# A change to a kernel

A Trainium2 kernel in raw Bass. Each change is traced through the code before it is run; then its result is given, and at the end why.

## The inputs

The reference program's inputs, by name, type and shape:

~~~text
x: float32 [64, 768]
src: int32 [2048]
dst: int32 [2048]
edge_attr_256: float32 [2048, 256]
edge_attr_32: float32 [2048, 32]
node_type_6: int32 [64]
L0_gnn_Wn: float32 [768, 768]
L0_gnn_bn: float32 [768]
L0_gnn_We: float32 [768, 256]
L0_gnn_be: float32 [768]
L0_gnn_W1: float32 [3, 768, 1536]
L0_gnn_b1: float32 [3, 768]
L0_gnn_ln_g: float32 [3, 768]
L0_gnn_ln_b: float32 [3, 768]
L0_gnn_W2: float32 [3, 768, 768]
L0_gnn_b2: float32 [3, 768]
L0_gnn_Wqkv: float32 [2304, 768]
L0_gnn_bqkv: float32 [2304]
L0_gnn_Wo: float32 [768, 768]
L0_gnn_bo: float32 [768]
L0_ffn_slots: float32 [64, 768]
L0_ffn_scale: float32 [64]
L0_ffn_fc1_weight: float32 [64, 768, 48]
L0_ffn_fc1_bias: float32 [64, 48]
L0_ffn_fc2_weight: float32 [64, 48, 768]
L0_ffn_fc2_bias: float32 [64, 768]
L0_ffn_norm_weight: float32 [768]
L1_gnn_W_type: float32 [6, 768, 768]
L1_gnn_b_type: float32 [6, 768]
L1_gnn_msg_W1: float32 [1536, 768]
L1_gnn_msg_b1: float32 [768]
L1_gnn_msg_W2: float32 [768, 768]
L1_gnn_msg_b2: float32 [768]
L1_gnn_edge_W1: float32 [32, 192]
L1_gnn_edge_b1: float32 [192]
L1_gnn_edge_W2: float32 [192, 1]
L1_gnn_edge_b2: float32 [1]
L1_gnn_agg_W1: float32 [768, 768]
L1_gnn_agg_b1: float32 [768]
L1_gnn_agg_W2: float32 [768, 768]
L1_gnn_agg_b2: float32 [768]
L1_gnn_out_W: float32 [768, 768]
L1_gnn_out_b: float32 [768]
L1_gnn_ln_g: float32 [768]
L1_gnn_ln_b: float32 [768]
L1_ffn_enc_w: float32 [768, 64]
L1_ffn_enc_b: float32 [64]
L1_ffn_sw_w: float32 [64, 8]
L1_ffn_sw_b: float32 [8]
L1_ffn_w1: float32 [8, 768, 64]
L1_ffn_b1: float32 [8, 64]
L1_ffn_w2: float32 [8, 64, 768]
L1_ffn_b2: float32 [8, 768]
~~~

## The kernel

This version passes the check below. Parts that the changes do not touch are left out, as marked.

~~~python
import concourse.bass as bass
from concourse import mybir
from contextlib import ExitStack
N = 64
E = 2048
D = 768
HALF = D // 2
P = 128
NI = D // P
NJ = NI // 2
L = 3
DE = 256
DA = 32
H4 = D // 4
HEADS = 8
DH = D // HEADS
HJ = HEADS // 2
F = 48
TYPES = 6
R = 64
X = 8
TE = E // P
NB = N * F // D
SB = N // 32
Q = D // 4
SLOT = 3 * D
RING = 13
EPS = 1e-5
ROW_BE, ROW_BN, ROW_B1, ROW_B2, ROW_BQKV, ROW_BO, ROW_FC1 = 0, 1, 2, 5, 8, 11, 12
ROW_TYPE, ROW_MSG1, ROW_AGG1, ROW_AGG2, ROW_OUT, ROW_FFN1, ROW_EDGE1 = 16, 22, 23, 24, 25, 26, 27
ROW_NORM, ROW_LNG, ROW_LNB, ROW_EDGE2 = 28, 29, 30, 31
ROW_MSG2, ROW_FFN2, ROW_FC2 = 32, 33, 64
C_G, C_B, C_ENCB, C_SCALE = 0, L * NI, 2 * L * NI, 2 * L * NI + 1
COL_PACK = 2 * L * NI + 2
def chunk(i):
    return 3 * (i % 2) + i // 2
def load_order():
    order = [("ef", 0), ("ef", 1), ("We", 0), ("Wn", 0), ("Wn", 1)]
    for l in range(L):
        order += [(f"W1a{l}", 0), (f"W1a{l}", 1), (f"W1b{l}", 0), (f"W1b{l}", 1), (f"W2{l}", 0), (f"W2{l}", 1)]
    order += [(f"W{c}", k) for c in "qkvo" for k in range(2)]
    order += [(f"fc1{b}", k) for b in range(NB) for k in range(2)]
    order += [(f"fc2{b}", k) for b in range(NB) for k in range(2)]
    order += [(f"Wt{t}", k) for t in range(TYPES) for k in range(2)]
    order += [("Wma", 0), ("Wmb", 0), ("Wma", 1), ("Wmb", 1)]
    order += [(w, k) for w in ("Wm2", "Wg1", "Wg2", "Wout", "w1", "w2") for k in range(2)]
    return order
def part_width(name):
    return {"ef": TE // 2 * DE, "We": 2 * D, "w1": 3 * X * R, "w2": 2 * D}.get(name, SLOT)
LOADS = load_order()
LOAD = {part: k for k, part in enumerate(LOADS)}
COMBINES = ["x0", "slots", "l0", "l1", "l2", "f0", "tok", "g1", "go", "f1"]
POWERS = ["x0", "slots", "l0", "l1", "l2", "f0", "tok", "g1", "go", "f1"]
TURNS = ["x0", "edges", "slots", "l0", "l1", "l2", "nodes", "attn", "tok", "xn1", "h", "msg", "agg1", "agg2", "h2", "x3"]
GATES = [2, 4, 6, 8]
CONSTS = ["ident", "mix", "iota", "blocks", "small", "pair", "fills", "slotmask", "probs"]
def build(nc, ins, out):
    fp32, bf16, i32, f32r = mybir.dt.float32, mybir.dt.bfloat16, mybir.dt.int32, mybir.dt.float32r
    ALU, ACT, AX = mybir.AluOpType, mybir.ActivationFunctionType, mybir.AxisListType
    ctx = ExitStack()
    with ctx:
        def sb(name, shape, dt=fp32):
            return ctx.enter_context(nc.sbuf_tensor(name, shape, dt))
        def bank(name):
            return ctx.enter_context(nc.psum_tensor(name, [P, 512], fp32))
        def sem(name):
            return ctx.enter_context(nc.semaphore(name))
        ring = sb("ring", [P, RING, SLOT])
        bias = sb("bias", [P, D])
# ... lines 70 to 72 left out
        x0 = sb("x0", [P, HALF])
        x1 = sb("x1", [P, HALF])
        x2 = sb("x2", [P, HALF])
        x3 = sb("x3", [P, HALF])
        nodes = sb("nodes", [P, HALF])
        row = sb("row", [P, HALF])
        keep = sb("keep", [P, HALF])
        hrow = sb("hrow", [P, HALF])
        tmp = sb("tmp", [P, HALF])
        cols = sb("cols", [P, NI, N])
        slots = sb("slots", [P, HALF])
        slots_t = sb("slots_t", [P, NI, N])
        edges2 = sb("edges2", [P, NJ, 4, N])
        comb = sb("comb", [P, NJ, 4, N])
# ... lines 87 to 99 left out
        pair = sb("pair", [P, E], f32r)
        pq = sb("pq", [P, 2, D], f32r)
# ... lines 102 to 105 left out
        gatesel = sb("gatesel", [P, N])
        routesel = sb("routesel", [P, N])
        ident = sb("ident", [P, P])
# ... lines 109 to 111 left out
        eps3 = sb("eps3", [P, 3])
        nhalf = sb("nhalf", [P, 1])
        slotmask = sb("slotmask", [P, NJ, P], bf16)
        scratch = sb("scratch", [P, 1])
        stat6 = sb("stat6", [P, 6])
        mv = sb("mv", [P, len(COMBINES), 2])
        sc = sb("sc", [P, len(COMBINES), 4])
        pin = sb("pin", [P, len(POWERS)])
        pout = sb("pout", [P, len(POWERS)])
# ... lines 121 to 147 left out
        msg = big[:, 0:3 * D].rearrange("p (k c) -> p k c", k=3)
# ... lines 149 to 158 left out
        pr = sb("pr", [P, X])
        cand = sb("cand", [P, X])
        route = sb("route", [P, X])
        route_pad = sb("route_pad", [N, P])
        T = [bank(f"T{k}") for k in range(3)]
        ACC = [bank(f"ACC{k}") for k in range(4)]
        SM = bank("SM")
        arrived = [sem(f"arrived{k}") for k in range(RING)]
        ring_used = sem("ring_used")
        x_in, idx_in, type_in, bias_in, col_in, tail_in = (sem(n) for n in ("x_in", "idx_in", "type_in", "bias_in", "col_in", "tail_in"))
        ew1_clear = sem("ew1_clear")
# ... lines 170 to 173 left out
        dve_link, act_link = sem("dve_link"), sem("act_link")
        stats_ready, combined, power_asked, power_done = sem("stats_ready"), sem("combined"), sem("power_asked"), sem("power_done")
        rows_ready, turned_a, turned_b, cols_a, cols_b = sem("rows_ready"), sem("turned_a"), sem("turned_b"), sem("cols_a"), sem("cols_b")
# ... lines 177 to 184 left out
        logits_made, logits_max, soft_made, soft_ready, soft_turned = sem("logits_made"), sem("logits_max"), sem("soft_made"), sem("soft_ready"), sem("soft_turned")
        weights_act, weights_dve, mixed_made, mixed_a, mixed_b = sem("weights_act"), sem("weights_dve"), sem("mixed_made"), sem("mixed_a"), sem("mixed_b")
        hid_made, hid_turned, hid_masked, y_ready, mix_out = sem("hid_made"), sem("hid_turned"), sem("hid_masked"), sem("y_ready"), sem("mix_out")
        typed_ready, typesel_ready, pq_dve = sem("typed_ready"), sem("typesel_ready"), sem("pq_dve")
        pair_turned, pq_round = sem("pair_turned"), sem("pq_round")
        pair_ready, gathered, msg_act, msg_dve, scattered = sem("pair_ready"), sem("gathered"), sem("msg_act"), sem("msg_dve"), sem("scattered")
        enc_made, enc_ready, route_made, route_max, route_exp = sem("enc_made"), sem("enc_ready"), sem("route_made"), sem("route_max"), sem("route_exp")
        route_ready, route_turned, routesel_ready = sem("route_ready"), sem("route_turned"), sem("routesel_ready")
        gelu_made, exp_turned, exp_cols, final_ready = sem("gelu_made"), sem("exp_turned"), sem("exp_cols"), sem("final_ready")
        def used(name, part=1):
            return LOAD[name, part] + 1
        def slot(name, part):
            k = LOAD[name, part]
            return ring[:, k % RING, 0:part_width(name)]
        def at(names, name):
            return names.index(name) + 1
        def halves(ap, n=HALF):
            return [(h, ap[h * N:(h + 1) * N, 0:n]) for h in range(2)]
        block = ctx.enter_context(nc.Block())
        @block.sync
        def _(sp):
            sp.dma_start(x0[:, :], ins["x"]).then_inc(x_in, 16)
            for k, (name, part) in enumerate(LOADS):
                if k >= RING:
                    sp.wait_ge(ring_used, k - RING + 1)
                src = ins[name]
                w = part_width(name)
                sp.dma_start(slot(name, part), src[:, part * w:(part + 1) * w]).then_inc(arrived[k % RING], 16)
            sp.wait_ge(final_ready, 1)
            sp.dma_start(out, row[:, :]).then_inc(out_done, 16)
            sp.wait_ge(out_done, 16)
# ... lines 216 to 218 left out
            def link(op):
                links[0] += 1
                op.then_inc(pool_link, 1)
                pool.wait_ge(pool_link, links[0])
            made = [0]
            def done(op):
                made[0] += 1
                op.then_inc(consts_made, 1)
                pool.wait_ge(consts_made, made[0])
            def diagonal(ap, base, pattern, fill):
                return nc.gpsimd.affine_select(out=ap, in_=ap, pattern=pattern, compare_op=ALU.not_equal, fill=fill,
                                               base=base, channel_multiplier=1)
# ... lines 231 to 245 left out
            def power(name):
                k = POWERS.index(name)
                pool.wait_ge(power_asked, k + 1)
                nc.gpsimd.tensor_tensor(pout[:, k:k + 1], pin[:, k:k + 1], nhalf[:, :], ALU.pow).then_inc(power_done, 1)
# ... lines 250 to 270 left out
            def gate_products(first, last):
                for u in range(first, last):
                    pool.wait_ge(gate_relu, u + 1)
                    if u >= 2:
                        pool.wait_ge(gate_red, u - 1)
                    nc.gpsimd.tensor_tensor(eprod[:, u % 2, :], ehid[:, u % 2, :], rows4[:, 3, :], ALU.mult).then_inc(gate_mult, 1)
# ... lines 277 to 286 left out
        def _(pe):
            def mm(o, lhsT, rhs, start=True, stop=True):
                return nc.tensor.matmul(o, lhsT, rhs, start=start, stop=stop)
            def ready(name, part):
                k = LOAD[name, part]
                pe.wait_ge(arrived[k % RING], 16 * (k // RING + 1))
            def combine(name, sums=False):
                k = COMBINES.index(name)
                pe.wait_ge(stats_ready, k + 1)
                last = mm(SM[:, 0:2], mean2[:, :], mv[:, k, :])
                if not sums:
                    last = mm(SM[:, 2:3], diff2[:, :], mv[:, k, 0:1])
                last.then_inc(combined, 1)
            def turn(name, src):
                pe.wait_ge(rows_ready, at(TURNS, name))
                for j in range(NJ):
                    o = T[j // 2][:, (j % 2) * P:(j % 2 + 1) * P]
                    last = nc.tensor.transpose(o, src[:, j * P:(j + 1) * P], ident[:, :])
                    if j == 1:
                        last.then_inc(turned_a, 1)
                last.then_inc(turned_b, 1)
            def pick(k, n=N):
                return ident[:, k:k + 1].to_broadcast([P, n])
            def add_bias(acc, k, stat=None, width=HALF, end=False):
                for h in range(2):
                    last = mm(acc[h * N:(h + 1) * N, 0:width], pick(k) if stat is None else stat,
                              bias[:, h * width:(h + 1) * width], True, end)
                return last
            def product(acc, stationary, name, turn_name=None, first=False, end=True, width=HALF, per=3, n=NI):
                for i in range(n):
                    if turn_name and i == 0:
                        pe.wait_ge(cols_a, at(TURNS, turn_name))
                    if turn_name and i == 4:
                        pe.wait_ge(cols_b, at(TURNS, turn_name))
                    if i % per == 0:
                        ready(name, i // per)
                    w = slot(name, i // per).rearrange("p (i c) -> p i c", i=per)
                    for h in range(2):
                        last = mm(acc[h * N:(h + 1) * N, 0:width], stationary(i),
                                  w[:, i % per, h * width:(h + 1) * width], first and i == 0, end and i == n - 1)
                    if i % per == per - 1:
                        last.then_inc(ring_used, 1)
            def chunks(t):
                return lambda i: t[:, i, :]
# ... lines 331 to 383 left out
            def gate_hidden(first, last):
                for u in range(first, last):
                    acc = ACC[2 + u % 2]
                    if u >= 2:
                        pe.wait_ge(gate_relu, u - 1)
                    mm(acc[:, 0:2 * H4], pick(ROW_EDGE1, P), bias[:, 0:2 * H4], True, False)
                    mm(acc[:, 0:2 * H4], ea[:, u // 2, :], ew1[:, (u % 2) * 2 * H4:(u % 2 + 1) * 2 * H4], False, True)\
                        .then_inc(gate_made, 1)
# ... lines 392 to 487 left out
            def turn_hidden(k):
                pe.wait_ge(hid_made, 2 * k + 2)
                for j in range(NJ):
                    last = nc.tensor.transpose(T[1 + k][:, j * P:(j + 1) * P], hid[:, k, j * P:(j + 1) * P], ident[:, :])
                last.then_inc(hid_turned, 1)
# ... lines 493 to 520 left out
            last.then_inc(mix_out, 1)
            pe.wait_ge(typesel_ready, 1)
            add_bias(ACC[0], None, typesel[:, :])
            combine("g1")
            turn("xn1", keep)
            for t in range(TYPES):
                pe.wait_ge(typed_ready, t + 1)
                product(ACC[0], lambda i: typed[:, t, i, :], f"Wt{t}", end=t == TYPES - 1)
            for f in range(2):
                mm(ACC[1 + f][N:P, 0:HALF], pick(ROW_MSG1), bias[:, f * HALF:(f + 1) * HALF], True, False)
            turn("h", hrow)
            pe.wait_ge(cols_a, at(TURNS, "h"))
            pe.wait_ge(cols_b, at(TURNS, "h"))
            for i in range(NI):
                if i % 3 == 0:
                    ready("Wma", i // 3)
                    ready("Wmb", i // 3)
                wa = slot("Wma", i // 3).rearrange("p (i c) -> p i c", i=3)
                wb = slot("Wmb", i // 3).rearrange("p (i c) -> p i c", i=3)
                for f in range(2):
                    cs = slice(f * HALF, (f + 1) * HALF)
                    last_a = mm(ACC[1 + f][0:N, 0:HALF], cols[:, i, :], wa[:, i % 3, cs], i == 0, i == NI - 1)
                    last_b = mm(ACC[1 + f][N:P, 0:HALF], cols[:, i, :], wb[:, i % 3, cs], False, i == NI - 1)
                if i % 3 == 2:
                    last_a.then_inc(ring_used, 1)
                    last_b.then_inc(ring_used, 1)
            banks = [(T[0], T[1]), (T[2], SM), (ACC[3], ACC[1])]
            def gather(t):
                if t >= 3:
                    pe.wait_ge(msg_act, t - 2)
                    pe.wait_ge(msg_dve, t - 2)
                for f in range(2):
                    for k in range(2):
                        last = mm(banks[t % 3][f][:, 0:HALF], pair[:, t * P:(t + 1) * P],
                                  pq[:, k, f * HALF:(f + 1) * HALF], k == 0, k == 1)
                last.then_inc(gathered, 1)
            def scatter(t):
                pe.wait_ge(msg_act, t + 1)
                pe.wait_ge(msg_dve, t + 1)
                for h in range(2):
                    last = mm(ACC[0][h * N:(h + 1) * N, 0:HALF], to_dst[:, t, :], msg[:, t % 3, h * HALF:(h + 1) * HALF],
                              t == 0, t == TE - 1)
                last.then_inc(scattered, 1)
            pe.wait_ge(pq_dve, 1)
            gather(0)
            gather(1)
            for t in range(TE):
                if t + 2 < TE:
                    gather(t + 2)
                scatter(t)
            pe.wait_ge(gsum_ready, 1)
            add_bias(ACC[1], None, gatesel[:, :])
            turn("msg", row)
            product(ACC[1], chunks(cols), "Wm2", "msg")
            add_bias(ACC[2], ROW_AGG1)
            turn("agg1", row)
            product(ACC[2], chunks(cols), "Wg1", "agg1")
            add_bias(ACC[1], ROW_AGG2)
            turn("agg2", row)
            product(ACC[1], chunks(cols), "Wg2", "agg2")
            add_bias(ACC[2], ROW_OUT)
            turn("h2", row)
            product(ACC[2], chunks(cols), "Wout", "h2")
            add_bias(ACC[0], ROW_FFN1, width=4 * R)
            combine("go")
            combine("f1")
            turn("x3", row)
            pe.wait_ge(encw_in, 16)
            pe.wait_ge(cols_a, at(TURNS, "x3"))
            pe.wait_ge(cols_b, at(TURNS, "x3"))
            for i in range(NI):
                last = mm(ACC[3][0:R, 0:N], encw[:, i, :], cols[:, i, :], i == 0, i == NI - 1)
# ... lines 593 to 596 left out
            product(ACC[0], chunks(cols), "w1", width=4 * R)
            pe.wait_ge(route_ready, 1)
            nc.tensor.transpose(ACC[3][:, 0:N], route_pad[:, :], ident[0:N, 0:N]).then_inc(route_turned, 1)
            pe.wait_ge(gelu_made, 1)
            for j in range(2):
                last = nc.tensor.transpose(T[0][:, j * P:(j + 1) * P], tmp[:, j * P:(j + 1) * P], ident[:, :])
            last.then_inc(exp_turned, 1)
            pe.wait_ge(routesel_ready, 1)
            add_bias(ACC[1], None, routesel[:, :])
            pe.wait_ge(exp_cols, 1)
            product(ACC[1], chunks(cols), "w2", per=2, n=4)
        @block.vector
        def _(dve):
            v = nc.vector
            links = [0]
            def link(op):
                links[0] += 1
                op.then_inc(dve_link, 1)
                dve.wait_ge(dve_link, links[0])
            def statistics(name, src, eps):
                k = COMBINES.index(name)
                link(v.bn_stats(stat6[:, :], src))
                v.bn_aggr(mv[:, k, :], stat6[:, :]).then_inc(stats_ready, 1)
                dve.wait_ge(combined, k + 1)
                if eps is None:
                    link(v.tensor_copy(sc[:, k, 0:3], SM[:, 0:3]))
                else:
                    link(v.tensor_tensor(sc[:, k, 0:3], SM[:, 0:3], eps[:, :], ALU.add))
            def moments(name, src):
                k = COMBINES.index(name)
                statistics(name, src, eps3)
                q = POWERS.index(name)
                v.scalar_tensor_tensor(out=pin[:, q:q + 1], in0=sc[:, k, 2:3], scalar=sc[:, k, 2:3], in1=sc[:, k, 1:2],
                                       op0=ALU.mult, op1=ALU.add).then_inc(power_asked, 1)
            def root(name):
                q = POWERS.index(name)
                dve.wait_ge(power_done, q + 1)
                return pout[:, q:q + 1]
            def normalise(dst, name, src):
                r = root(name)
                k = COMBINES.index(name)
                return v.tensor_scalar(dst, src, sc[:, k, 0:1], r, ALU.subtract, ALU.mult)
            def collect(name, dst=None):
                dve.wait_ge(turned_a, at(TURNS, name))
                v.tensor_copy(cols[:, 0:4, :] if dst is None else dst, T[0][:, 0:4 * N]).then_inc(cols_a, 1)
            def sums_root(name, src, squares, least):
                k, q = COMBINES.index(name), POWERS.index(name)
                link(v.tensor_tensor_reduce(out=squares, in0=src, in1=src, scale=1.0, scalar=0.0, op0=ALU.mult,
                                            op1=ALU.add, accum_out=mv[:, k, 0:1]))
                v.tensor_copy(mv[:, k, 1:2], mv[:, k, 0:1]).then_inc(stats_ready, 1)
                dve.wait_ge(combined, k + 1)
                v.tensor_scalar(pin[:, q:q + 1], SM[:, 0:1], 2.0, least, ALU.mult, ALU.max).then_inc(power_asked, 1)
# ... lines 649 to 657 left out
            def onehot(o, c0):
                return v.tensor_tensor(o, idxf[:, c0:c0 + TE].unsqueeze(2).to_broadcast([P, TE, N]),
                                       irow[:, :].unsqueeze(1).to_broadcast([P, TE, N]), ALU.is_equal)
# ... lines 661 to 769 left out
            v.tensor_scalar(row[:, :], tmp[:, :], root("tok"), None, ALU.mult).then_inc(rows_ready, 1)
# ... lines 771 to 796 left out
            moments("g1", x2[:, :])
            normalise(keep[:, :], "g1", x2[:, :]).then_inc(rows_ready, 1)
            collect("xn1")
            dve.wait_ge(cols_a, at(TURNS, "xn1"))
            dve.wait_ge(cols_b, at(TURNS, "xn1"))
            for t in range(TYPES):
                v.tensor_tensor(typed[:, t, :, :], cols[:, :, :], typemask[:, t, :].unsqueeze(1).to_broadcast([P, NI, N]),
                                ALU.mult).then_inc(typed_ready, 1)
            dve.wait_ge(ring_used, used(f"Wt{TYPES - 1}"))
            v.tensor_copy(hrow[:, :], ACC[0][:, 0:HALF]).then_inc(rows_ready, 1)
            collect("h")
            dve.wait_ge(rows_kept, 4)
            link(v.tensor_tensor(x2[:, :], x2[:, :], rows4[:, 2, :], ALU.add))
            dve.wait_ge(ring_used, used("Wmb"))
            link(v.tensor_copy(pq[:, 0, HALF:D], ACC[2][:, 0:HALF]))
            v.tensor_tensor(pq[:, 1, HALF:D], ACC[2][:, 0:HALF], pq[:, 0, HALF:D].bitcast(fp32), ALU.subtract)
            dve.wait_ge(pq_round, 1)
            v.tensor_tensor(pq[:, 1, 0:HALF], ACC[1][:, 0:HALF], pq[:, 0, 0:HALF].bitcast(fp32), ALU.subtract)\
                .then_inc(pq_dve, 1)
            second = [T[1], SM, ACC[1]]
            for t in range(TE):
                dve.wait_ge(gathered, t + 1)
                if t >= 3:
                    dve.wait_ge(scattered, t - 2)
                v.tensor_scalar(msg[:, t % 3, HALF:D], second[t % 3][:, 0:HALF], gate[:, t:t + 1], 0.0, ALU.mult, ALU.max)\
                    .then_inc(msg_dve, 1)
            dve.wait_ge(scattered, TE)
            v.tensor_copy(row[:, :], ACC[0][:, 0:HALF]).then_inc(rows_ready, 1)
            collect("msg")
            dve.wait_ge(ring_used, used("Wm2"))
            v.tensor_copy(row[:, :], ACC[1][:, 0:HALF]).then_inc(rows_ready, 1)
            collect("agg1")
            dve.wait_ge(ring_used, used("Wg1"))
            v.tensor_scalar(row[:, :], ACC[2][:, 0:HALF], 0.0, None, ALU.max).then_inc(rows_ready, 1)
            collect("agg2")
            dve.wait_ge(ring_used, used("Wg2"))
            v.tensor_tensor(row[:, :], ACC[1][:, 0:HALF], hrow[:, :], ALU.add).then_inc(rows_ready, 1)
            collect("h2")
            dve.wait_ge(ring_used, used("Wout"))
            link(v.tensor_tensor(tmp[:, :], ACC[2][:, 0:HALF], keep[:, :], ALU.add))
            moments("go", tmp[:, :])
            ko = COMBINES.index("go")
            link(v.scalar_tensor_tensor(out=hrow[:, :], in0=tmp[:, :], scalar=sc[:, ko, 0:1], in1=rows4[:, 1, :],
                                        op0=ALU.subtract, op1=ALU.mult))
            link(v.scalar_tensor_tensor(out=x3[:, :], in0=hrow[:, :], scalar=root("go"), in1=x2[:, :],
                                        op0=ALU.mult, op1=ALU.add))
            moments("f1", x3[:, :])
            normalise(row[:, :], "f1", x3[:, :]).then_inc(rows_ready, 1)
            collect("x3")
            dve.wait_ge(enc_made, 1)
            v.tensor_scalar(enc_t[:, :, :], ACC[3][0:R, 0:N].unsqueeze(1).to_broadcast([R, 2, N]),
                            colp[0:R, C_ENCB:C_ENCB + 1], None, ALU.add).then_inc(enc_ready, 1)
            dve.wait_ge(route_made, 1)
            link(v.tensor_tensor(lg[:, :], T[2][:, 0:X], tail[:, 0:X], ALU.add))
            v.tensor_reduce(small[:, 4:5], lg[:, :], AX.X, ALU.max, negate=True).then_inc(route_max, 1)
            dve.wait_ge(route_exp, 1)
            link(v.reciprocal(small[:, 6:7], small[:, 5:6]))
# ... lines 854 to 857 left out
            link(v.tensor_reduce(mx[:, 0:1], cand[:, :], AX.X, ALU.max))
            link(v.tensor_scalar(route[:, :], cand[:, :], mx[:, 0:1], small[:, 7:8], ALU.is_equal, ALU.mult))
            v.tensor_copy(route_pad[:, ROW_FFN2:ROW_FFN2 + X], route[0:N, :]).then_inc(route_ready, 1)
            dve.wait_ge(act_link, 1)
            for h in range(2):
                rows = slice(h * N, (h + 1) * N)
                last = v.tensor_tensor(tmp[rows, 0:4 * R].rearrange("p (e r) -> p e r", e=4),
                                       hrow[rows, 0:4 * R].rearrange("p (e r) -> p e r", e=4),
                                       route[rows, 4 * h:4 * h + 4].unsqueeze(2).to_broadcast([N, 4, R]), ALU.mult)
            last.then_inc(gelu_made, 1)
            dve.wait_ge(route_turned, 1)
            v.tensor_copy(routesel[:, :], ACC[3][:, 0:N]).then_inc(routesel_ready, 1)
            dve.wait_ge(exp_turned, 1)
            v.tensor_copy(cols[:, 0:4, :], T[0][:, 0:4 * N].rearrange("p (i n) -> p i n", n=N)).then_inc(exp_cols, 1)
            dve.wait_ge(ring_used, used("w2"))
            v.tensor_tensor(row[:, :], ACC[1][:, 0:HALF], x3[:, :], ALU.add).then_inc(final_ready, 1)
        @block.scalar
        def _(act):
            a = nc.scalar
            def copy(dst, src):
                return a.activation(dst, src, ACT.Copy)
            def collect(name, dst=None):
                act.wait_ge(turned_b, at(TURNS, name))
                copy(cols[:, 4:6, :] if dst is None else dst,
                     T[1][:, 0:2 * N].rearrange("p (i n) -> p i n", n=N)).then_inc(cols_b, 1)
# ... lines 883 to 909 left out
            def gate_hidden(first, last):
                for u in range(first, last):
                    act.wait_ge(gate_made, u + 1)
                    if u >= 2:
                        act.wait_ge(gate_mult, u - 1)
                    a.activation(ehid[:, u % 2, :], ACC[2 + u % 2][:, 0:2 * H4], ACT.Relu).then_inc(gate_relu, 1)
# ... lines 916 to 953 left out
            for c in range(4):
                rows = slice(32 * c, 32 * c + 32)
                copy(combine_w[rows, c % 2, :, c // 2 * N:(c // 2 + 1) * N],
                     T[0][rows, P:(1 + SB) * P].rearrange("p (k n) -> p k n", k=SB)[:, :, 0:N]).then_inc(weights_act, 1)
            for b in range(NB):
                act.wait_ge(ring_used, used(f"fc1{b}"))
                a.activation(hid[:, b // 2, b % 2 * Q:(b % 2 + 1) * Q], ACC[b][:, 0:Q], ACT.Gelu).then_inc(hid_made, 1)
            for k in range(SB):
                act.wait_ge(ring_used, used(f"fc2{2 * k + 1}"))
                copy(mixed[:, k, :], ACC[k][:, 0:Q]).then_inc(y_ready, 1)
            collect("xn1")
            collect("h")
            act.wait_ge(ring_used, used("Wmb"))
            copy(pq[:, 0, 0:HALF], ACC[1][:, 0:HALF]).then_inc(pq_round, 1)
            first = [T[0], T[2], ACC[3]]
            act.wait_ge(gate_ready, 1)
            for t in range(TE):
                act.wait_ge(gathered, t + 1)
                if t >= 3:
                    act.wait_ge(scattered, t - 2)
                a.activation(msg[:, t % 3, 0:HALF], first[t % 3][:, 0:HALF], ACT.Relu, scale=gate[:, t:t + 1]).then_inc(msg_act, 1)
            for name in ("msg", "agg1", "agg2", "h2", "x3"):
                collect(name)
            act.wait_ge(route_max, 1)
            a.activation(pe_[:, :], lg[:, :], ACT.Exp, bias=small[:, 4:5], accum_out=small[:, 5:6]).then_inc(route_exp, 1)
            act.wait_ge(ring_used, used("w1"))
            a.activation(hrow[:, 0:4 * R], ACC[0][:, 0:4 * R], ACT.Gelu).then_inc(act_link, 1)
def _weight(w, groups=1):
    import numpy as np
    rows, cols = w.shape
    n = rows // P
    half = n // 2
    order = [half * (i % 2) + i // 2 for i in range(n)]
    return np.ascontiguousarray(w.reshape(n, P, cols)[order].transpose(1, 0, 2)).reshape(P, n * cols)
def _halves(x):
    import numpy as np
    return np.ascontiguousarray(x.reshape(N, 2, HALF).transpose(1, 0, 2)).reshape(P, HALF)
def kernel(**inputs):
# ... lines 992 to 1013 left out
        a[f"fc2{b}"] = fc2[b]
    for t in range(TYPES):
        a[f"Wt{t}"] = _weight(g["L1_gnn_W_type"][t])
    a["Wma"], a["Wmb"] = _weight(g["L1_gnn_msg_W1"][:D]), _weight(g["L1_gnn_msg_W1"][D:])
    for k, n in (("Wm2", "msg_W2"), ("Wg1", "agg_W1"), ("Wg2", "agg_W2"), ("Wout", "out_W")):
        a[k] = _weight(g["L1_gnn_" + n])
    a["w1"] = _weight(g["L1_ffn_w1"].transpose(1, 0, 2).reshape(D, X * R))
# ... lines 1021 to 1023 left out
    bias = np.zeros((P, D), np.float32)
    bias[ROW_BE], bias[ROW_BN], bias[ROW_BO] = g["L0_gnn_be"], g["L0_gnn_bn"], g["L0_gnn_bo"]
# ... lines 1026 to 1029 left out
    bias[ROW_MSG1], bias[ROW_MSG2] = g["L1_gnn_msg_b1"], g["L1_gnn_msg_b2"]
    bias[ROW_AGG1], bias[ROW_AGG2], bias[ROW_OUT] = g["L1_gnn_agg_b1"], g["L1_gnn_agg_b2"], g["L1_gnn_out_b"]
# ... lines 1032 to 1034 left out
    bias[ROW_NORM], bias[ROW_LNG], bias[ROW_LNB] = g["L0_ffn_norm_weight"], g["L1_gnn_ln_g"], g["L1_gnn_ln_b"]
# ... lines 1036 to 1052 left out
    for name, v in a.items():
        v = np.ascontiguousarray(v)
        arrays[f"in_{name}"] = v
        ins[name] = nc.dram_tensor(f"in_{name}", v.shape, mybir.dt.from_np(v.dtype), kind="ExternalInput").ap()
    out = nc.dram_tensor("out", (P, HALF), mybir.dt.float32, kind="ExternalOutput").ap()
# ... lines 1058 to 1062 left out
~~~

## The check

Each version is built for the chip and then run in the instruction-level simulator with its race detector on. The run must end, and the outputs must be finite and agree with the reference within bounds. A version can fail by a data race, a semaphore race, a deadlock, NaN or inf, wrong values, a read of memory that it has not written, or a refusal by the build. The simulator fills memory that was never written with NaN and refuses most reads of bytes that still belong to an earlier tile. The race detector takes semaphore waits and drains, with what follows from them, as order. Queue order serves between TensorE's matmuls and transposes, except in the row-tile case below; on another engine it does not order a compute instruction's write after an earlier compute instruction's read, whatever the distance. It also counts as data races, when nothing orders them, two engines on one PSUM bank and 32-partition quadrant, reads included; two matmuls from different row tiles of one tiling mode into one bank and quadrant; and two Pool instructions in which different Q7 cores both read or both write the same 16 partitions, the cores being counted from each operand's start partition. A wait on an engine's compute instruction covers its earlier compute instructions. Most reads of SBUF or PSUM bytes last written under another tensor's name are refused, padding included.

## Change 1, to the kernel above

~~~diff
--- before.py
+++ after.py
@@ -42,7 +42,7 @@
     order += [(f"fc1{b}", k) for b in range(NB) for k in range(2)]
     order += [(f"fc2{b}", k) for b in range(NB) for k in range(2)]
     order += [(f"Wt{t}", k) for t in range(TYPES) for k in range(2)]
-    order += [("Wma", 0), ("Wmb", 0), ("Wma", 1), ("Wmb", 1)]
+    order += [("Wm", k) for k in range(4)]
     order += [(w, k) for w in ("Wm2", "Wg1", "Wg2", "Wout", "w1", "w2") for k in range(2)]
     return order
 def part_width(name):
@@ -51,7 +51,9 @@
 LOAD = {part: k for k, part in enumerate(LOADS)}
 COMBINES = ["x0", "slots", "l0", "l1", "l2", "f0", "tok", "g1", "go", "f1"]
 POWERS = ["x0", "slots", "l0", "l1", "l2", "f0", "tok", "g1", "go", "f1"]
-TURNS = ["x0", "edges", "slots", "l0", "l1", "l2", "nodes", "attn", "tok", "xn1", "h", "msg", "agg1", "agg2", "h2", "x3"]
+TURNS = ["x0", "edges", "slots", "l0", "l1", "l2", "nodes", "attn", "tok", "xn1", "h", "x3"]
+CHAIN = ["Wm2", "Wg1", "Wg2", "Wout"]
+LEFT = 2 * P
 GATES = [2, 4, 6, 8]
 CONSTS = ["ident", "mix", "iota", "blocks", "small", "pair", "fills", "slotmask", "probs"]
 def build(nc, ins, out):
@@ -80,6 +82,8 @@
         hrow = sb("hrow", [P, HALF])
         tmp = sb("tmp", [P, HALF])
         cols = sb("cols", [P, NI, N])
+        cols2 = sb("cols2", [P, NI, N])
+        hbias = sb("hbias", [P, HALF])
         slots = sb("slots", [P, HALF])
         slots_t = sb("slots_t", [P, NI, N])
         edges2 = sb("edges2", [P, NJ, 4, N])
@@ -114,6 +118,7 @@
         slotmask = sb("slotmask", [P, NJ, P], bf16)
         scratch = sb("scratch", [P, 1])
         stat6 = sb("stat6", [P, 6])
+        stat6b = sb("stat6b", [P, 2, 6])
         mv = sb("mv", [P, len(COMBINES), 2])
         sc = sb("sc", [P, len(COMBINES), 4])
         pin = sb("pin", [P, len(POWERS)])
@@ -159,10 +164,12 @@
         pr = sb("pr", [P, X])
         cand = sb("cand", [P, X])
         route = sb("route", [P, X])
+        route4 = sb("route4", [P, X // 2])
         route_pad = sb("route_pad", [N, P])
         T = [bank(f"T{k}") for k in range(3)]
         ACC = [bank(f"ACC{k}") for k in range(4)]
         SM = bank("SM")
+        chain_acc = [(ACC[1], ACC[3]), (ACC[2], T[2])]
         arrived = [sem(f"arrived{k}") for k in range(RING)]
         ring_used = sem("ring_used")
         x_in, idx_in, type_in, bias_in, col_in, tail_in = (sem(n) for n in ("x_in", "idx_in", "type_in", "bias_in", "col_in", "tail_in"))
@@ -185,9 +192,12 @@
         logits_made, logits_max, soft_made, soft_ready, soft_turned = sem("logits_made"), sem("logits_max"), sem("soft_made"), sem("soft_ready"), sem("soft_turned")
         weights_act, weights_dve, mixed_made, mixed_a, mixed_b = sem("weights_act"), sem("weights_dve"), sem("mixed_made"), sem("mixed_a"), sem("mixed_b")
         hid_made, hid_turned, hid_masked, y_ready, mix_out = sem("hid_made"), sem("hid_turned"), sem("hid_masked"), sem("y_ready"), sem("mix_out")
-        typed_ready, typesel_ready, pq_dve = sem("typed_ready"), sem("typesel_ready"), sem("pq_dve")
-        pair_turned, pq_round = sem("pair_turned"), sem("pq_round")
-        pair_ready, gathered, msg_act, msg_dve, scattered = sem("pair_ready"), sem("gathered"), sem("msg_act"), sem("msg_dve"), sem("scattered")
+        typed_ready, typesel_ready = sem("typed_ready"), sem("typesel_ready")
+        pair_turned, pq_left, pq_round, pq_rest = (sem(n) for n in ("pair_turned", "pq_left", "pq_round", "pq_rest"))
+        tail_bias = sem("tail_bias")
+        left_made, left_ready, left_turned, left_cols = (sem(n) for n in ("left_made", "left_ready", "left_turned", "left_cols"))
+        right_ready, right_turned, right_cols = (sem(n) for n in ("right_ready", "right_turned", "right_cols"))
+        pair_ready, gathered_left, gathered_right, msg_act, msg_dve, scattered = sem("pair_ready"), sem("gathered_left"), sem("gathered_right"), sem("msg_act"), sem("msg_dve"), sem("scattered")
         enc_made, enc_ready, route_made, route_max, route_exp = sem("enc_made"), sem("enc_ready"), sem("route_made"), sem("route_max"), sem("route_exp")
         route_ready, route_turned, routesel_ready = sem("route_ready"), sem("route_turned"), sem("routesel_ready")
         gelu_made, exp_turned, exp_cols, final_ready = sem("gelu_made"), sem("exp_turned"), sem("exp_cols"), sem("final_ready")
@@ -526,34 +536,31 @@
             for t in range(TYPES):
                 pe.wait_ge(typed_ready, t + 1)
                 product(ACC[0], lambda i: typed[:, t, i, :], f"Wt{t}", end=t == TYPES - 1)
+            add_bias(T[2], ROW_AGG2, end=True)
+            add_bias(ACC[3], ROW_OUT, end=True).then_inc(tail_bias, 1)
             for f in range(2):
                 mm(ACC[1 + f][N:P, 0:HALF], pick(ROW_MSG1), bias[:, f * HALF:(f + 1) * HALF], True, False)
             turn("h", hrow)
             pe.wait_ge(cols_a, at(TURNS, "h"))
             pe.wait_ge(cols_b, at(TURNS, "h"))
-            for i in range(NI):
-                if i % 3 == 0:
-                    ready("Wma", i // 3)
-                    ready("Wmb", i // 3)
-                wa = slot("Wma", i // 3).rearrange("p (i c) -> p i c", i=3)
-                wb = slot("Wmb", i // 3).rearrange("p (i c) -> p i c", i=3)
-                for f in range(2):
-                    cs = slice(f * HALF, (f + 1) * HALF)
-                    last_a = mm(ACC[1 + f][0:N, 0:HALF], cols[:, i, :], wa[:, i % 3, cs], i == 0, i == NI - 1)
-                    last_b = mm(ACC[1 + f][N:P, 0:HALF], cols[:, i, :], wb[:, i % 3, cs], False, i == NI - 1)
-                if i % 3 == 2:
-                    last_a.then_inc(ring_used, 1)
-                    last_b.then_inc(ring_used, 1)
+            def pq_product(k):
+                ready("Wm", k)
+                w = slot("Wm", k).rearrange("p (i a c) -> p i a c", i=3, a=2)
+                f = k // 2
+                for i in range(3 * (k % 2), 3 * (k % 2) + 3):
+                    mm(ACC[1 + f][0:N, 0:HALF], cols[:, i, :], w[:, i % 3, 0, :], i == 0, i == NI - 1)
+                    last = mm(ACC[1 + f][N:P, 0:HALF], cols[:, i, :], w[:, i % 3, 1, :], False, i == NI - 1)
+                last.then_inc(ring_used, 1)
             banks = [(T[0], T[1]), (T[2], SM), (ACC[3], ACC[1])]
-            def gather(t):
+            def gather(t, f):
                 if t >= 3:
-                    pe.wait_ge(msg_act, t - 2)
-                    pe.wait_ge(msg_dve, t - 2)
-                for f in range(2):
-                    for k in range(2):
-                        last = mm(banks[t % 3][f][:, 0:HALF], pair[:, t * P:(t + 1) * P],
-                                  pq[:, k, f * HALF:(f + 1) * HALF], k == 0, k == 1)
-                last.then_inc(gathered, 1)
+                    pe.wait_ge((msg_act, msg_dve)[f], t - 2)
+                for k in range(2):
+                    if t == 0 and f == 1:
+                        pe.wait_ge((pq_round, pq_rest)[k], 1)
+                    last = mm(banks[t % 3][f][:, 0:HALF], pair[:, t * P:(t + 1) * P],
+                              pq[:, k, f * HALF:(f + 1) * HALF], k == 0, k == 1)
+                last.then_inc((gathered_left, gathered_right)[f], 1)
             def scatter(t):
                 pe.wait_ge(msg_act, t + 1)
                 pe.wait_ge(msg_dve, t + 1)
@@ -561,26 +568,63 @@
                     last = mm(ACC[0][h * N:(h + 1) * N, 0:HALF], to_dst[:, t, :], msg[:, t % 3, h * HALF:(h + 1) * HALF],
                               t == 0, t == TE - 1)
                 last.then_inc(scattered, 1)
-            pe.wait_ge(pq_dve, 1)
-            gather(0)
-            gather(1)
+            for k in range(3):
+                pq_product(k)
+            pe.wait_ge(pq_left, 1)
+            gather(0, 0)
+            gather(1, 0)
+            pq_product(3)
+            gather(0, 1)
+            gather(1, 1)
             for t in range(TE):
                 if t + 2 < TE:
-                    gather(t + 2)
+                    gather(t + 2, 0)
+                    gather(t + 2, 1)
                 scatter(t)
+            def turn_left(src):
+                n = turns[0]
+                pe.wait_ge(left_ready, n + 1)
+                for j in range(2):
+                    last = nc.tensor.transpose(T[0][:, j * P:(j + 1) * P], src[:, j * P:(j + 1) * P], ident[:, :])
+                last.then_inc(left_turned, 1)
+            def turn_right(src):
+                n = turns[0]
+                pe.wait_ge(right_ready, n + 1)
+                nc.tensor.transpose(T[1][:, 0:P], src[:, LEFT:HALF], ident[:, :]).then_inc(right_turned, 1)
+                turns[0] += 1
+            turns = [0]
             pe.wait_ge(gsum_ready, 1)
-            add_bias(ACC[1], None, gatesel[:, :])
-            turn("msg", row)
-            product(ACC[1], chunks(cols), "Wm2", "msg")
-            add_bias(ACC[2], ROW_AGG1)
-            turn("agg1", row)
-            product(ACC[2], chunks(cols), "Wg1", "agg1")
-            add_bias(ACC[1], ROW_AGG2)
-            turn("agg2", row)
-            product(ACC[1], chunks(cols), "Wg2", "agg2")
-            add_bias(ACC[2], ROW_OUT)
-            turn("h2", row)
-            product(ACC[2], chunks(cols), "Wout", "h2")
+            def chain_bias(n, stat):
+                for side, (lo, hi) in enumerate(((0, LEFT), (LEFT, HALF))):
+                    for h in range(2):
+                        mm(chain_acc[n % 2][side][h * N:(h + 1) * N, 0:hi - lo], stat,
+                           bias[:, h * HALF + lo:h * HALF + hi], True, False)
+            chain_bias(0, gatesel[:, :])
+            turn_left(row)
+            turn_right(row)
+            chain_bias(1, pick(ROW_AGG1))
+            for n, name in enumerate(CHAIN):
+                turned = (cols, cols2)[n % 2]
+                for side, (lo, hi) in enumerate(((0, LEFT), (LEFT, HALF))):
+                    for i in range(NI):
+                        if side == 0 and i == 0:
+                            pe.wait_ge(left_cols, n + 1)
+                        if side == 0 and i == 4:
+                            pe.wait_ge(right_cols, n + 1)
+                        if side == 0 and i % 3 == 0:
+                            ready(name, i // 3)
+                        if side == 1 and i == 4 and n < len(CHAIN) - 1:
+                            turn_left(row)
+                        w = slot(name, i // 3).rearrange("p (i c) -> p i c", i=3)
+                        for h in range(2):
+                            last = mm(chain_acc[n % 2][side][h * N:(h + 1) * N, 0:hi - lo], turned[:, i, :],
+                                      w[:, i % 3, h * HALF + lo:h * HALF + hi], n >= 2 and i == 0, i == NI - 1)
+                        if side == 1 and i % 3 == 2:
+                            last.then_inc(ring_used, 1)
+                    if side == 0:
+                        last.then_inc(left_made, 1)
+                if n < len(CHAIN) - 1:
+                    turn_right(row)
             add_bias(ACC[0], ROW_FFN1, width=4 * R)
             combine("go")
             combine("f1")
@@ -597,12 +641,12 @@
             product(ACC[0], chunks(cols), "w1", width=4 * R)
             pe.wait_ge(route_ready, 1)
             nc.tensor.transpose(ACC[3][:, 0:N], route_pad[:, :], ident[0:N, 0:N]).then_inc(route_turned, 1)
+            pe.wait_ge(routesel_ready, 1)
+            add_bias(ACC[1], None, routesel[:, :])
             pe.wait_ge(gelu_made, 1)
             for j in range(2):
                 last = nc.tensor.transpose(T[0][:, j * P:(j + 1) * P], tmp[:, j * P:(j + 1) * P], ident[:, :])
             last.then_inc(exp_turned, 1)
-            pe.wait_ge(routesel_ready, 1)
-            add_bias(ACC[1], None, routesel[:, :])
             pe.wait_ge(exp_cols, 1)
             product(ACC[1], chunks(cols), "w2", per=2, n=4)
         @block.vector
@@ -613,18 +657,22 @@
                 links[0] += 1
                 op.then_inc(dve_link, 1)
                 dve.wait_ge(dve_link, links[0])
-            def statistics(name, src, eps):
+            def statistics(name, src, eps, pieces=None):
                 k = COMBINES.index(name)
-                link(v.bn_stats(stat6[:, :], src))
-                v.bn_aggr(mv[:, k, :], stat6[:, :]).then_inc(stats_ready, 1)
+                if pieces is None:
+                    link(v.bn_stats(stat6[:, :], src))
+                    v.bn_aggr(mv[:, k, :], stat6[:, :]).then_inc(stats_ready, 1)
+                else:
+                    link(v.bn_stats(pieces[:, 1, :], src))
+                    v.bn_aggr(mv[:, k, :], pieces[:, :, :]).then_inc(stats_ready, 1)
                 dve.wait_ge(combined, k + 1)
                 if eps is None:
                     link(v.tensor_copy(sc[:, k, 0:3], SM[:, 0:3]))
                 else:
                     link(v.tensor_tensor(sc[:, k, 0:3], SM[:, 0:3], eps[:, :], ALU.add))
-            def moments(name, src):
+            def moments(name, src, pieces=None):
                 k = COMBINES.index(name)
-                statistics(name, src, eps3)
+                statistics(name, src, eps3, pieces)
                 q = POWERS.index(name)
                 v.scalar_tensor_tensor(out=pin[:, q:q + 1], in0=sc[:, k, 2:3], scalar=sc[:, k, 2:3], in1=sc[:, k, 1:2],
                                        op0=ALU.mult, op1=ALU.add).then_inc(power_asked, 1)
@@ -805,36 +853,55 @@
             dve.wait_ge(ring_used, used(f"Wt{TYPES - 1}"))
             v.tensor_copy(hrow[:, :], ACC[0][:, 0:HALF]).then_inc(rows_ready, 1)
             collect("h")
+            dve.wait_ge(tail_bias, 1)
             dve.wait_ge(rows_kept, 4)
+            v.tensor_tensor(hbias[:, :], T[2][:, 0:HALF], hrow[:, :], ALU.add)
+            v.tensor_tensor(keep[:, :], ACC[3][:, 0:HALF], keep[:, :], ALU.add)
             link(v.tensor_tensor(x2[:, :], x2[:, :], rows4[:, 2, :], ALU.add))
-            dve.wait_ge(ring_used, used("Wmb"))
-            link(v.tensor_copy(pq[:, 0, HALF:D], ACC[2][:, 0:HALF]))
-            v.tensor_tensor(pq[:, 1, HALF:D], ACC[2][:, 0:HALF], pq[:, 0, HALF:D].bitcast(fp32), ALU.subtract)
+            dve.wait_ge(ring_used, used("Wm", 1))
+            link(v.tensor_copy(pq[:, 0, 0:HALF], ACC[1][:, 0:HALF]))
+            v.tensor_tensor(pq[:, 1, 0:HALF], ACC[1][:, 0:HALF], pq[:, 0, 0:HALF].bitcast(fp32), ALU.subtract)\
+                .then_inc(pq_left, 1)
             dve.wait_ge(pq_round, 1)
-            v.tensor_tensor(pq[:, 1, 0:HALF], ACC[1][:, 0:HALF], pq[:, 0, 0:HALF].bitcast(fp32), ALU.subtract)\
-                .then_inc(pq_dve, 1)
+            v.tensor_tensor(pq[:, 1, HALF:D], ACC[2][:, 0:HALF], pq[:, 0, HALF:D].bitcast(fp32), ALU.subtract)\
+                .then_inc(pq_rest, 1)
             second = [T[1], SM, ACC[1]]
             for t in range(TE):
-                dve.wait_ge(gathered, t + 1)
+                dve.wait_ge(gathered_right, t + 1)
                 if t >= 3:
                     dve.wait_ge(scattered, t - 2)
                 v.tensor_scalar(msg[:, t % 3, HALF:D], second[t % 3][:, 0:HALF], gate[:, t:t + 1], 0.0, ALU.mult, ALU.max)\
                     .then_inc(msg_dve, 1)
+            def left_out(n):
+                dve.wait_ge(left_turned, n + 1)
+                v.tensor_copy((cols, cols2)[n % 2][:, 0:4, :], T[0][:, 0:LEFT]).then_inc(left_cols, 1)
             dve.wait_ge(scattered, TE)
-            v.tensor_copy(row[:, :], ACC[0][:, 0:HALF]).then_inc(rows_ready, 1)
-            collect("msg")
-            dve.wait_ge(ring_used, used("Wm2"))
-            v.tensor_copy(row[:, :], ACC[1][:, 0:HALF]).then_inc(rows_ready, 1)
-            collect("agg1")
-            dve.wait_ge(ring_used, used("Wg1"))
-            v.tensor_scalar(row[:, :], ACC[2][:, 0:HALF], 0.0, None, ALU.max).then_inc(rows_ready, 1)
-            collect("agg2")
-            dve.wait_ge(ring_used, used("Wg2"))
-            v.tensor_tensor(row[:, :], ACC[1][:, 0:HALF], hrow[:, :], ALU.add).then_inc(rows_ready, 1)
-            collect("h2")
+            v.tensor_copy(row[:, 0:LEFT], ACC[0][:, 0:LEFT]).then_inc(left_ready, 1)
+            left_out(0)
+            for n, name in enumerate(CHAIN[:-1]):
+                for side, cs in enumerate((slice(0, LEFT), slice(LEFT, HALF))):
+                    if side == 0:
+                        dve.wait_ge(left_made, n + 1)
+                        dve.wait_ge(right_turned, n + 1)
+                    else:
+                        dve.wait_ge(ring_used, used(name))
+                    acc = chain_acc[n % 2][side][:, 0:cs.stop - cs.start]
+                    if name == "Wm2":
+                        op = v.tensor_copy(row[:, cs], acc)
+                    elif name == "Wg1":
+                        op = v.tensor_scalar(row[:, cs], acc, 0.0, None, ALU.max)
+                    else:
+                        op = v.tensor_tensor(row[:, cs], acc, hbias[:, cs], ALU.add)
+                    op.then_inc(left_ready if side == 0 else right_ready, 1)
+                    if side == 0:
+                        left_out(n + 1)
+            acc = chain_acc[(len(CHAIN) - 1) % 2]
+            dve.wait_ge(left_made, len(CHAIN))
+            link(v.tensor_tensor(tmp[:, 0:LEFT], acc[0][:, 0:LEFT], keep[:, 0:LEFT], ALU.add))
+            v.bn_stats(stat6b[:, 0, :], tmp[:, 0:LEFT])
             dve.wait_ge(ring_used, used("Wout"))
-            link(v.tensor_tensor(tmp[:, :], ACC[2][:, 0:HALF], keep[:, :], ALU.add))
-            moments("go", tmp[:, :])
+            link(v.tensor_tensor(tmp[:, LEFT:HALF], acc[1][:, 0:HALF - LEFT], keep[:, LEFT:HALF], ALU.add))
+            moments("go", tmp[:, LEFT:HALF], stat6b)
             ko = COMBINES.index("go")
             link(v.scalar_tensor_tensor(out=hrow[:, :], in0=tmp[:, :], scalar=sc[:, ko, 0:1], in1=rows4[:, 1, :],
                                         op0=ALU.subtract, op1=ALU.mult))
@@ -858,15 +925,15 @@
             link(v.tensor_reduce(mx[:, 0:1], cand[:, :], AX.X, ALU.max))
             link(v.tensor_scalar(route[:, :], cand[:, :], mx[:, 0:1], small[:, 7:8], ALU.is_equal, ALU.mult))
             v.tensor_copy(route_pad[:, ROW_FFN2:ROW_FFN2 + X], route[0:N, :]).then_inc(route_ready, 1)
-            dve.wait_ge(act_link, 1)
             for h in range(2):
                 rows = slice(h * N, (h + 1) * N)
-                last = v.tensor_tensor(tmp[rows, 0:4 * R].rearrange("p (e r) -> p e r", e=4),
-                                       hrow[rows, 0:4 * R].rearrange("p (e r) -> p e r", e=4),
-                                       route[rows, 4 * h:4 * h + 4].unsqueeze(2).to_broadcast([N, 4, R]), ALU.mult)
-            last.then_inc(gelu_made, 1)
+                v.tensor_copy(route4[rows, :], route[rows, 4 * h:4 * h + 4])
             dve.wait_ge(route_turned, 1)
             v.tensor_copy(routesel[:, :], ACC[3][:, 0:N]).then_inc(routesel_ready, 1)
+            dve.wait_ge(act_link, 1)
+            v.tensor_tensor(tmp[:, 0:4 * R].rearrange("p (e r) -> p e r", e=4),
+                            hrow[:, 0:4 * R].rearrange("p (e r) -> p e r", e=4),
+                            route4[:, :].unsqueeze(2).to_broadcast([P, 4, R]), ALU.mult).then_inc(gelu_made, 1)
             dve.wait_ge(exp_turned, 1)
             v.tensor_copy(cols[:, 0:4, :], T[0][:, 0:4 * N].rearrange("p (i n) -> p i n", n=N)).then_inc(exp_cols, 1)
             dve.wait_ge(ring_used, used("w2"))
@@ -963,17 +1030,22 @@
                 copy(mixed[:, k, :], ACC[k][:, 0:Q]).then_inc(y_ready, 1)
             collect("xn1")
             collect("h")
-            act.wait_ge(ring_used, used("Wmb"))
-            copy(pq[:, 0, 0:HALF], ACC[1][:, 0:HALF]).then_inc(pq_round, 1)
+            act.wait_ge(ring_used, used("Wm", 3))
+            copy(pq[:, 0, HALF:D], ACC[2][:, 0:HALF]).then_inc(pq_round, 1)
             first = [T[0], T[2], ACC[3]]
             act.wait_ge(gate_ready, 1)
             for t in range(TE):
-                act.wait_ge(gathered, t + 1)
+                act.wait_ge(gathered_left, t + 1)
                 if t >= 3:
                     act.wait_ge(scattered, t - 2)
                 a.activation(msg[:, t % 3, 0:HALF], first[t % 3][:, 0:HALF], ACT.Relu, scale=gate[:, t:t + 1]).then_inc(msg_act, 1)
-            for name in ("msg", "agg1", "agg2", "h2", "x3"):
-                collect(name)
+            act.wait_ge(scattered, TE)
+            act.wait_ge(left_ready, 1)
+            copy(row[:, LEFT:HALF], ACC[0][:, LEFT:HALF]).then_inc(right_ready, 1)
+            for n in range(len(CHAIN)):
+                act.wait_ge(right_turned, n + 1)
+                copy((cols, cols2)[n % 2][:, 4:6, :], T[1][:, 0:2 * N].rearrange("p (i n) -> p i n", n=N)).then_inc(right_cols, 1)
+            collect("x3")
             act.wait_ge(route_max, 1)
             a.activation(pe_[:, :], lg[:, :], ACT.Exp, bias=small[:, 4:5], accum_out=small[:, 5:6]).then_inc(route_exp, 1)
             act.wait_ge(ring_used, used("w1"))
@@ -1014,7 +1086,8 @@
         a[f"fc2{b}"] = fc2[b]
     for t in range(TYPES):
         a[f"Wt{t}"] = _weight(g["L1_gnn_W_type"][t])
-    a["Wma"], a["Wmb"] = _weight(g["L1_gnn_msg_W1"][:D]), _weight(g["L1_gnn_msg_W1"][D:])
+    both = [_weight(w).reshape(P, NI, 2, HALF) for w in (g["L1_gnn_msg_W1"][:D], g["L1_gnn_msg_W1"][D:])]
+    a["Wm"] = np.stack(both, axis=2).transpose(0, 3, 1, 2, 4).reshape(P, 4 * SLOT)
     for k, n in (("Wm2", "msg_W2"), ("Wg1", "agg_W1"), ("Wg2", "agg_W2"), ("Wout", "out_W")):
         a[k] = _weight(g["L1_gnn_" + n])
     a["w1"] = _weight(g["L1_ffn_w1"].transpose(1, 0, 2).reshape(D, X * R))
~~~

### Trace

1. Hunks in diff order.
- `load_order`: Wma/Wmb become four parts of `Wm`.
- `TURNS` loses msg, agg1, agg2, h2. `CHAIN` and `LEFT`=256 are new.
- New SBUF: `cols2`, `hbias`, `stat6b`, `route4`. `chain_acc` = (ACC1, ACC3), (ACC2, T2).
- Semaphores: `pq_dve` and `gathered` go; `pq_left`, `pq_rest`, `tail_bias`, the left/right sets and `gathered_left/right` come.
- PE: tail biases in T2 and ACC3, `pq_product`, split gathers, the split chain, the `routesel` bias moved earlier.
- DVE: `pieces` statistics, `hbias`, `keep` updated in place, the split chain, `route4`.
- ACT: pq right half, right columns.
- Host: `Wm` packing.

2. Host layout. Each `_weight` is [P,6,2,384]. `stack(axis=2)` gives [P,i,a,f,c], and the transpose gives [P,f,i,a,c], 9216 columns = 4*2304. Part k holds f=k//2 and i from 3*(k%2), which is how `pq_product` views it. The contents match.

3. Tail biases. Could T2 or ACC3 still have a reader? PE has passed `typed_ready` 6 (DVE), which DVE raises after its own wait for `cols_b` xn1 (ACT), and that covers the earlier reads on both engines. DVE reads both banks after `tail_bias` 1. Gather(1,0) rewrites T2 and gather(2,0) rewrites ACC3, both after `pe.wait_ge(pq_left, 1)`, which DVE raises later than `hbias` and `keep`. `hrow` and `keep` had been transposed before, so DVE's waits for `turned_a` and `cols_b` order those reads. The `link` on x2 covers both new writes. Each instruction has one PSUM input.

4. pq. Parts 0 and 1 finish ACC1, and DVE waits `used("Wm", 1)`. Part 2 meanwhile writes ACC2, another bank. After part 3 ACT rounds ACC2, and `pq_round` orders DVE's subtraction after it. Gather(0,1) waits `pq_round` for k=0 and `pq_rest` for k=1. Gather(1,1) writes SM, last read long before. Gather(2,1) writes ACC1, whose DVE reads precede `pq_left`; ACT no longer reads ACC1. The start flags in ACC1 and ACC2 clear only the lower quadrants at i=0, so the ROW_MSG1 bias in the upper ones survives.

5. Gather trips. At t=3 T0 needs `msg_act` 1 (its ACT reader) and T1 needs `msg_dve` 1. At t=15 the waits are 13 and 13. Scatter(15) waits 16 on both, so every gather bank is free for the chain.

6. Chain entry. DVE copies row[:,0:256] from ACC0, and ACT waits `left_ready` 1 before reading the same bank. `right_ready` has two incrementing engines: ACT gives 1, and DVE gives 2 only after `used("Wm2")`, which PE reaches after waiting for 1. Those increments are ordered.

7. Chain n=0. PE waits `left_cols` 1 and `right_cols` 1, fills ACC1 left, raises `left_made` 1, and fills ACC3 for i=0..3. It then waits `left_ready` 2. DVE needs `left_made` 1 and `right_turned` 1, both already issued, so there is no cycle. DVE reads ACC1 while PE writes ACC3. T0 is rewritten after `left_cols` 1, T1 after `right_cols` 1. Its biases came from `gatesel` with start true, so the product accumulates with start false.

8. Chain n=1 uses ACC2/T2 and `cols2`, with waits of 2. For n=2, `cols` is rewritten after `left_turned` 3 and `right_turned` 3, behind the n=0 products. ACC1 and ACC3 restart after PE has waited `left_ready` 2 and `right_ready` 2. For n=3, ACC2/T2 were read before `left_ready` 3 and `right_ready` 3, both waited. Left turns total 1+3 = 4, left copies 1+3 = 4, right turns 4, ACT copies 4. All counts meet.

9. Values. Wm2 is copied, Wg1 is clamped, Wg2 adds `hbias` (AGG2 plus h), and Wout adds `keep` (OUT plus xn1). Columns 0..3 come from row blocks 0 and 1, columns 4 and 5 from block 2, the same order as the weights. `ring_used` rises only on side 1, after both sides have read the slot.

10. Statistics. Pieces cover 256 and 128 columns. The first `bn_stats` has no link of its own, but the next linked addition completes later and covers it. `bn_aggr` must weight pieces by count; the Trainium skill does not say how it weights. A six-value record has room for counts, and the existing even/odd records are of that form, so a weighted mean is the likely reading.

11. Tail. `turn("x3", row)` is entry 12, and `rows_ready` loses four increments as `TURNS` loses four names. T0 and T1 are free after `left_cols` 4 and `right_cols` 4. ACC0's FFN1 bias follows `right_ready` 1, the last reader's signal. ACC1 takes the routesel bias after its n=2 read.

12. `route4`. Two DVE copies write it after `route_ready` was raised, and a later DVE `tensor_tensor` reads it. Does a wait cover them? `route_turned` follows `route_ready`, which precedes the copies. `act_link` follows w1 only. No semaphore closes this read after write. Between the last copy and the read stands the `routesel` copy. The Trainium skill, in "VectorE: DVE Perf Modes", measures stale same-engine reads between consecutive instructions and says one intervening DVE instruction removes the staleness. Its quadrant model points the same way: the second copy's output starts at partition 64 and the routesel output at 0, so the routesel copy is held until earlier ones finish. The stated check denies queue order for a write after an earlier read at any distance; this is the opposite pair, with something in between. It remains the one open risk, since a detector counting only waits would flag it.

13. `tmp` rewrite. Its earlier reader in the "go" step was linked, so write-after-read is ordered. `route4` inputs start at partition 0 together with `hrow`. `cols` is rewritten after `exp_turned`, behind the w1 product. The routesel reorder makes no cycle: `routesel_ready` needs only `route_turned`.

14. Space grows by about 3.1 KiB; the total cannot be formed from the printed lines.

15. Weighing: every cross-engine access closes on a wait, counts agree, and values agree. The riskiest new access is the `route4` read. It is separated by the line `v.tensor_copy(routesel[:, :], ACC[3][:, 0:N])` rather than by a wait, so a data race is the main alternative. The forecast leans to a pass, with real doubt.

Verdict before the run: it passes the check (chance of passing: 60 in 100).

### Result

The version failed with a data race.

~~~text
RaceCondition: Single-core race (core 0)
READ(route4) without proper synchronization with prior op WRITE(route4) which is DVE instruction #196, but this READ is only synchronized with DVE instructions through #195.
Prior Instruction I-1957 : DVE TensorCopy out=[dt.float32@route4_set:[[4, 64], [1, 4]]] in=[dt.float32@route_set:[[8, 64], [1, 4]]] 
Current Instruction I-1962 : DVE TensorTensor wait:S[act_link]>=1 out=[dt.float32@tmp_set:[[384, 128], [1, 256]]] in=[dt.float32@hrow_set:[[384, 128], [1, 256]], dt.float32@route4_set:[[4, 128], [1, 4], [0, 64]]] op=AluOpType.mult  update:S[gelu_made]++1
~~~

## Trying a fix

Step 12 found it: DVE `route4` write #196 stays open, because the I-1962 read is covered only through #195 and its `act_link` wait says nothing of either copy. A DVE-counted wait after the second copy covers both; the intervening `routesel` copy does not.

~~~diff
--- before.py
+++ after.py
@@ -928,5 +928,6 @@
             for h in range(2):
                 rows = slice(h * N, (h + 1) * N)
-                v.tensor_copy(route4[rows, :], route[rows, 4 * h:4 * h + 4])
+                last = v.tensor_copy(route4[rows, :], route[rows, 4 * h:4 * h + 4])
+            link(last)
             dve.wait_ge(route_turned, 1)
             v.tensor_copy(routesel[:, :], ACC[3][:, 0:N]).then_inc(routesel_ready, 1)
~~~

`link(last)` raises `dve_link` on the second copy and waits for the new count, and that wait covers the first copy too. It needs no other engine, so no cycle arises, and the counter in `links` keeps the numbers in step. What remains is what the race may have hidden: the values, above all the weighting of 256 and 128 columns by `bn_aggr`, and the short tail after this read. Every wait there looks closed. Chance of passing: 88 in 100.

The patched version passed the check.

The run confirms that `link(last)` closes the reported race and that no further fault showed; the patched version was not run on a chip. The patch cures the fault, since one real wait covers both copies. It keeps the change whole. The same increment could be waited for later, just before the `tensor_tensor` into `tmp`.

## Why change 1 failed

The deciding rule comes from the stated check: semaphore waits and drains make order, and between compute instructions of one engine queue order serves only for TensorE's matmuls and transposes, the row-tile case apart. Before the change the product read `route` itself, written under `link(...)`, so a wait already stood between write and read.

On a chip (not run) only the checker likely objects. "VectorE: DVE Perf Modes" measured the staleness removed by one intervening DVE operation, and the `routesel` copy intervenes. Its held model, which no vendor document describes, also holds that copy: its output starts in quadrant 0 after one in quadrant 2. The same page warns that the DVE drain does not make such a read safe.

The trace in hindsight. Step 12 went wrong in its weighing. It found the pair and wrote "No semaphore closes this read after write", then let the intervening copy and the quadrant model stand in for order. Those describe the chip. The check's exemption for queue order names TensorE alone, and its sentence on a write after an earlier read does not grant the opposite pair any order. Step 15 then set a line that is no wait against the detector and forecast a pass.

Step 3 is also loose about `hrow`: `turned_a` is raised at j = 1, before the third transpose reads its last block, and DVE does not wait for `cols_b` of "h" there. `hrow` is only read at that place, so it needed no such order. The reads of `keep` are ordered by the wait for `cols_b` of xn1, as the step says.

The passing run of the patched version bears out step 9 on values. It also shows that the 256 and 128 column pieces of step 10 give outputs within the bounds.

To carry over. When a temporary such as `route4` is written and read on one engine other than TensorE, find a semaphore wait or a drain that covers its last write before the read. Other instructions of that engine in between, or a wait whose chain starts before the write, do not count for this checker.
